# A change to a kernel

A Trainium2 kernel in Tile for eight cores. Each change is traced through the code before it is run; then its result is given, and at the end why.

## The inputs

From the reference program:

~~~python
kernel_name = 'mk_decoder_preln_d1_seqx_r8_5a46d4'
~~~

The reference program's inputs, by name, type and shape, before any split over the cores:

~~~text
x: bfloat16 [32, 128, 128]
ctx_1024: bfloat16 [32, 128, 128]
L0_attn_W_attn: bfloat16 [384, 128]
L0_attn_b_attn: bfloat16 [384]
L0_attn_W_proj: bfloat16 [128, 128]
L0_attn_b_proj: bfloat16 [128]
L0_xattn_Wk: bfloat16 [128, 128]
L0_xattn_Wv: bfloat16 [128, 128]
L0_xattn_bv: bfloat16 [128]
L0_xattn_Wq: bfloat16 [128, 128]
L0_xattn_bq: bfloat16 [128]
L0_xattn_Wo: bfloat16 [128, 128]
L0_xattn_bo: bfloat16 [128]
L0_ffn_router_w: bfloat16 [8, 128]
L0_ffn_w_gate: bfloat16 [8, 128, 256]
L0_ffn_w_up: bfloat16 [8, 128, 256]
L0_ffn_w_down: bfloat16 [8, 256, 128]
L0_ffn_sw_gate: bfloat16 [128, 256]
L0_ffn_sw_up: bfloat16 [128, 256]
L0_ffn_sw_down: bfloat16 [256, 128]
L0_ffn_gate_w: bfloat16 [1, 128]
~~~

## The kernel

This version passes the check below.

~~~python
import numpy as np
from contextlib import ExitStack
import concourse.bass as bass
import concourse.tile as tile
from concourse import mybir
from concourse.kernels.custom_comms.mesh import tile_mesh_allgather_device
F32 = mybir.dt.float32
I32 = mybir.dt.int32
BF = mybir.dt.bfloat16
FH = mybir.dt.float16
ALU = mybir.AluOpType
ACT = mybir.ActivationFunctionType
AX = mybir.AxisListType
ENG = mybir.EngineType
B, T, C, NH, HD, E, F = 4, 128, 128, 16, 8, 8, 256
G, GB = 2, 2
GT = GB * T
SC1 = float(1.0 / np.sqrt(HD))
SC2 = float(1.0 / np.sqrt(C))
LATE_ROUTER = 7000.0
BEFORE_SILU = 9000.0
RD_LO, RD_HI = 1e-30, 1e28
def input_shard_spec():
    s = (("core_a", "core_b", "hbm"), None, None)
    return {"x": s, "ctx_1024": s}
def _consts():
    d2 = np.arange(0, HD // 2, dtype=np.float32)
    theta = (1.0 / 10000.0 ** (2.0 * d2 / HD)).astype(np.float32)
    ang = np.einsum("n,d->nd", np.arange(1, T + 1, dtype=np.float32), theta)
    ang = np.concatenate([ang, ang], axis=-1)
    f = (np.cos(ang) + np.sin(ang)).astype(np.float32)
    frep = np.tile(f.T, (NH, 1)).astype(np.float32)
    perm = np.arange(T).reshape(T // 2, 2).T.reshape(-1)
    fq = np.zeros((128, 4, T), np.float32)
    for c in range(128):
        fq[c, (c % 32) // 8] = frep[c, perm]
    cf = np.concatenate([frep, fq.reshape(128, -1)], axis=1).astype(np.float32)
    sh = np.zeros((128, GB, 2, 128), np.float16)
    for b in range(GB):
        for j in range(2):
            for p in range(64):
                sh[64 * j + p, b, j, 64 * b + p] = 1.0
    return cf, sh.reshape(128, -1)
class Op:
    def __init__(self, eng, dur, fn, deps, uses):
        self.engs = eng if isinstance(eng, tuple) else (eng,)
        self.durs = dur if isinstance(dur, tuple) else (dur,)
        self.fns = fn if isinstance(fn, tuple) else (fn,)
        self.uses, self.deps = uses, list(dict.fromkeys(d for d in deps if d is not None))
        self.end = self.start = self.prio = None
        self.eng, self.dur, self.fn = self.engs[0], min(self.durs), self.fns[0]
class Psum:
    def __init__(self, pool, tag, shape, dt, name):
        self.args, self.tag, self.pool, self.t, self.users, self.held = (shape, dt, name), tag, pool, None, [], False
        self.last = None
    def __getitem__(self, key):
        if self.t is None:
            shape, dt, name = self.args
            self.t = self.pool.tile(shape, dt, name=name, tag=self.tag)
        return self.t[key]
class Plan:
    HOP = {"PE": 197.0, "ACT": 155.0, "DVE": 165.0, "POOL": 170.0, "DMA": 0.0}
    SAME = {"PE": 3.0, "ACT": 143.0, "DVE": 127.0, "POOL": 130.0, "DMA": 0.0}
    LOOK = 30.0
    SPARE = 1.5
    WARM_AT = 1500.0
    def __init__(self, slots):
        self.ops, self.slots = [], slots
        self.warm_end = self.warm_fn = None
    def op(self, eng, dur, fn, deps=(), uses=(), bias=0.0, after=0.0):
        o = Op(eng, dur, fn, list(deps), list(uses))
        o.bias, o.after, o.idx = bias, after, len(self.ops)
        for u in o.uses:
            u.users.append(o)
        self.ops.append(o)
        return o
    def order(self):
        ops = self.ops
        succ = {o: [] for o in ops}
        for o in ops:
            for d in o.deps:
                succ[d].append(o)
        def prio(o):
            if o.prio is None:
                o.prio = o.dur + max([self.HOP[o.eng] * 0.7 + prio(n) for n in succ[o]], default=0.0)
            return o.prio
        for o in ops:
            prio(o)
        free = {e: 0.0 for e in self.HOP}
        slot_free = {t: [0.0] * n for t, n in self.slots.items()}
        wait = {o: len(o.deps) for o in ops}
        ready, done, n_warm = [o for o in ops if not o.deps], [], 0
        if self.warm_end is not None:
            slot_free["d"].clear()
        while len(done) < len(ops) + n_warm:
            cands = {e: [] for e in free}
            for o in ready:
                t0 = o.after
                ok = True
                for u in o.uses:
                    if not u.held:
                        if not slot_free[u.tag]:
                            ok = False
                            break
                        t0 = max(t0, min(slot_free[u.tag]) + 200.0)
                if not ok:
                    continue
                opts = []
                banks = [u.last for u in o.uses if u.last is not None]
                for k, e in enumerate(o.engs):
                    t = max([t0, free[e]] + [d.end + (self.SAME[e] if d.eng == e else self.HOP[d.eng]) for d in o.deps]
                            + [d.end + (0.0 if d.eng == e else self.HOP[d.eng]) for d in banks])
                    opts.append((t + o.durs[k] + (self.SPARE * o.durs[k] if e == "DVE" else 0.0), t, k, e))
                end, t, k, e = min(opts)
                cands[e].append((t, o, k))
            best = None
            for e, cs in cands.items():
                if cs:
                    t0 = min(c[0] for c in cs)
                    t, o, k = max((c for c in cs if c[0] <= t0 + self.LOOK), key=lambda c: (c[1].prio + c[1].bias - c[0] + t0, -c[1].idx))
                    if best is None or t < best[0]:
                        best = (t, o, k)
            assert best is not None, "no instruction can be placed"
            t, o, k = best
            if o.engs[0] == "PE":
                if o is self.warm_end:
                    slot_free["d"].append(free["PE"])
                    self.warm_end = None
                while self.warm_end is not None:
                    start = max(free["PE"], self.WARM_AT)
                    w = Op("PE", 110.0 if start < 5000.0 else 70.0, self.warm_fn, [], [])
                    if start + w.dur + 60.0 > t:
                        break
                    w.start, w.end, w.idx = start, start + w.dur, -1
                    free["PE"] = w.end
                    done.append(w)
                    n_warm += 1
            o.eng, o.dur, o.fn = o.engs[k], o.durs[k], o.fns[k]
            o.start, o.end = t, t + o.dur
            if o.eng != "DMA":
                free[o.eng] = o.end
            for u in o.uses:
                u.last = o
                if not u.held:
                    u.held = True
                    slot_free[u.tag].remove(min(slot_free[u.tag]))
                if all(x.end is not None for x in u.users):
                    slot_free[u.tag].append(max(x.end for x in u.users))
            ready.remove(o)
            done.append(o)
            for n in succ[o]:
                wait[n] -= 1
                if wait[n] == 0:
                    ready.append(n)
        done.sort(key=lambda o: (o.start, o.idx))
        return done
def kernel(tc: tile.TileContext, ins: dict, outs: list) -> None:
    nc = tc.nc
    out = outs[0]
    cf_np, sh_np = _consts()
    cf_d = nc.inline_tensor(cf_np, name="const_f32")
    sh_d = nc.inline_tensor(sh_np, name="const_shift")
    V, S, PE, GP = nc.vector, nc.scalar, nc.tensor, nc.gpsimd
    with ExitStack() as es:
        P = es.enter_context(tc.tile_pool(name="persist", bufs=1))
        W = es.enter_context(tc.tile_pool(name="work", bufs=2))
        PM = es.enter_context(tc.psum_pool(name="ps_b", bufs=6))
        PA = es.enter_context(tc.psum_pool(name="ps_acc", bufs=1))
        PD = es.enter_context(tc.psum_pool(name="ps_warm", bufs=1))
        def load(eng, shape, dt, src, name):
            t = P.tile(shape, dt, name=name)
            eng.dma_start(out=t[:], in_=src)
            return t
        x_sb = P.tile([128, B, C], BF, name="x_sb")
        xv = ins["x"][:].rearrange("b t d -> t b d")
        nc.sync.dma_start(out=x_sb[:, 0:2, :], in_=xv[:, 0:2, :])
        wat = load(nc.scalar, [128, 3, C], BF, ins["L0_attn_W_attn"][:].rearrange("(g c) d -> c g d", g=3), "wat")
        S.preload_act_table_set("natural_log_exp_and_others")
        batt = load(nc.sync, [128, 3], BF, ins["L0_attn_b_attn"][:].rearrange("(g c) -> c g", g=3), "batt")
        ones = P.tile([128, 128], BF, name="ones")
        GP.memset(ones[:], 1.0)
        ih = P.tile([128, 128], FH, name="ih")
        ib = P.tile([128, 128], BF, name="ib")
        for dst in (ib, ih):
            GP.affine_select(out=dst[:], in_=ones[:], pattern=[[-1, 128]], compare_op=ALU.is_equal, fill=0.0,
                             base=0, channel_multiplier=1)
        cf = load(nc.sync, [128, 5 * T], F32, cf_d[:, :], "cf")
        nc.sync.dma_start(out=x_sb[:, 2:4, :], in_=xv[:, 2:4, :])
        ctx_sb = load(nc.gpsimd, [128, B, C], BF, ins["ctx_1024"][:].rearrange("b t d -> t b d"), "ctx_sb")
        wkx = load(nc.gpsimd, [128, C], BF, ins["L0_xattn_Wk"][:], "wkx")
        wqx = P.tile([128, C + 1], BF, name="wqx")
        nc.gpsimd.dma_start(out=wqx[:, 0:C], in_=ins["L0_xattn_Wq"][:])
        nc.sync.dma_start(out=wqx[:, C:C + 1], in_=ins["L0_xattn_bq"][:].unsqueeze(1))
        wox = load(nc.sync, [128, C], BF, ins["L0_xattn_Wo"][:], "wox")
        wvx = load(nc.sync, [128, C], BF, ins["L0_xattn_Wv"][:], "wvx")
        bvx = load(nc.sync, [128, 1], BF, ins["L0_xattn_bv"][:].unsqueeze(1), "bvx")
        wpr = load(nc.sync, [128, C], BF, ins["L0_attn_W_proj"][:], "wpr")
        borow = load(nc.sync, [1, C], BF, ins["L0_xattn_bo"][:].unsqueeze(0), "borow")
        bprow = load(nc.sync, [1, C], BF, ins["L0_attn_b_proj"][:].unsqueeze(0), "bprow")
        rw = P.tile([9, C], BF, name="rw")
        nc.sync.dma_start(out=rw[0:8, :], in_=ins["L0_ffn_router_w"][:])
        nc.sync.dma_start(out=rw[8:9, :], in_=ins["L0_ffn_gate_w"][:])
        wg = P.tile([128, 9, F], BF, name="wg")
        wu = P.tile([128, 9, F], BF, name="wu")
        wd = P.tile([128, 9, 2, C], BF, name="wd")
        nc.sync.dma_start(out=wg[:, 0:8, :], in_=ins["L0_ffn_w_gate"][:].rearrange("e d f -> d e f"))
        nc.sync.dma_start(out=wg[:, 8, :], in_=ins["L0_ffn_sw_gate"][:])
        nc.sync.dma_start(out=wu[:, 0:8, :], in_=ins["L0_ffn_w_up"][:].rearrange("e d f -> d e f"))
        nc.sync.dma_start(out=wu[:, 8, :], in_=ins["L0_ffn_sw_up"][:])
        nc.sync.dma_start(out=wd[:, 0:8, :, :], in_=ins["L0_ffn_w_down"][:].rearrange("e (k p) d -> p e k d", p=128))
        nc.sync.dma_start(out=wd[:, 8, :, :], in_=ins["L0_ffn_sw_down"][:].rearrange("(k p) d -> p k d", p=128))
        shf = load(nc.sync, [128, 2 * GB * C], FH, sh_d[:, :], "shf")
        pmat_t = P.tile([128, 2, T // 2], BF, name="pmat_t")
        GP.affine_select(out=pmat_t[:], in_=ones[:].rearrange("k (j p) -> k j p", j=2), pattern=[[-1, 2], [-2, T // 2]],
                         compare_op=ALU.is_equal, fill=0.0, base=0, channel_multiplier=1)
        tri_t = P.tile([128, 2, T // 2], BF, name="tri_t")
        GP.affine_select(out=tri_t[:], in_=ones[:].rearrange("k (j p) -> k j p", j=2), pattern=[[1, 2], [2, T // 2]],
                         compare_op=ALU.is_ge, fill=0.0, base=0, channel_multiplier=-1)
        pmat, tri = pmat_t[:].rearrange("k j p -> k (j p)"), tri_t[:].rearrange("k j p -> k (j p)")
        eps = P.tile([128, 1], F32, name="eps")
        V.memset(eps[:], 1e-5)
        vaug = P.tile([128, B, NH, HD + 1], FH, name="vaug")
        V.memset(vaug[:], 1.0)
        v2 = P.tile([128, B, C + 1], BF, name="v2")
        V.memset(v2[:], 1.0)
        onesb = ones
        frep, fq = cf[:, 0:T], cf[:, T:5 * T].rearrange("c (h t) -> c h t", h=4)
        def sb(shape, dt, name):
            return P.tile(shape, dt, name=name)
        def pm_(shape, dt, name):
            return Psum(PM, "b", shape, dt, name)
        PL = Plan({"b": 6, "y": 1, "d": 1})
        lean = [0.0]
        def op1(*a, **k):
            k["bias"] = k.get("bias", 0.0) + lean[0]
            return PL.op(*a, **k)
        op = op1
        dx = [op("DMA", 0, None, after=t) for t in (2450, 2450, 4600, 4600)]
        dwat = op("DMA", 0, None, after=3150)
        dcf = op("DMA", 0, None, after=4300)
        dctx = op("DMA", 0, None, after=5300)
        dw = op("DMA", 0, None, after=6300)
        drow = op("DMA", 0, None, after=7300)
        did = op("DMA", 0, None, after=3000)
        def norm(src, srcdep, dst, name, uses=(), eng="DVE", durs=(200, 223), newton=False):
            st, mv, rs = sb([128, 6], F32, "st" + name), sb([128, 2], F32, "mv" + name), sb([128, 1], F32, "rs" + name)
            a = op("DVE", durs[0], lambda: V.bn_stats(out=st[:], in_=src()), [srcdep], uses)
            m = a = op("DVE", 75, lambda: V.bn_aggr(out=mv[:], in_=st[:]), [a])
            if newton:
                ve, t = sb([128, 1], F32, "ve" + name), sb([128, 1], F32, "tn" + name)
                pl = lambda f, a: op("POOL", 148, f, [a], bias=-3000.0)
                a = pl(lambda: GP.tensor_scalar(out=ve[:], in0=mv[:, 1:2], scalar1=1e-5, scalar2=None, op0=ALU.add), a)
                a = pl(lambda: GP.tensor_scalar(out=rs[:].bitcast(I32), in0=ve[:].bitcast(I32), scalar1=-0.5, scalar2=1597463007.0,
                                                op0=ALU.mult, op1=ALU.add), a)
                for _ in range(3):
                    a = pl(lambda: GP.tensor_tensor(out=t[:], in0=rs[:], in1=rs[:], op=ALU.mult), a)
                    a = pl(lambda: GP.tensor_tensor(out=t[:], in0=t[:], in1=ve[:], op=ALU.mult), a)
                    a = pl(lambda: GP.tensor_scalar(out=t[:], in0=t[:], scalar1=-0.5, scalar2=1.5, op0=ALU.mult, op1=ALU.add), a)
                    a = pl(lambda: GP.tensor_tensor(out=rs[:], in0=rs[:], in1=t[:], op=ALU.mult), a)
            else:
                a = op("ACT", 188, lambda: S.activation(out=rs[:], in_=mv[:, 1:2], func=ACT.Ln, bias=eps[:]), [a])
                a = op("ACT", 94, lambda: S.activation(out=rs[:], in_=rs[:], func=ACT.Exp, scale=-0.5), [a])
                exps.append(a)
            E_ = V if eng == "DVE" else GP
            return op(eng, durs[1], lambda: E_.tensor_scalar(out=dst, in0=src(), scalar1=mv[:, 0:1], scalar2=rs[:], op0=ALU.subtract, op1=ALU.mult), [a, m], uses)
        def evac(dst, src, deps, uses, dur=(158, 131), **k):
            return op(("ACT", "DVE"), dur, (lambda: S.copy(out=dst, in_=src()), lambda: V.tensor_copy(out=dst, in_=src())), deps, uses, **k)
        def transp(dst, src, dep, name):
            tp = pm_([128, T], FH, "tp" + name)
            a = op("PE", 70, lambda: PE.transpose(tp[:], src, ih[:]), [dep, did], [tp])
            return evac(dst, lambda: tp[:], [a], [tp])
        exps, lates = [], []
        yb = [Psum(PA, "y", [128, NH, 16], F32, f"y{b}") for b in range(B)]
        wT_ps = pm_([128, 3, C], BF, "wT_ps")
        wT = sb([128, 4, C], BF, "wT")
        a = None
        for i in range(3):
            a = op("PE", 70, lambda i=i: PE.transpose(wT_ps[:, i, :], wat[:, i, :], ib[:]), [dwat, did], [wT_ps])
        owT = evac(wT[:, 0:3, :], lambda: wT_ps[:], [a], [wT_ps], (371, 460))
        qm, kT, xT = [sb([128, 4, T], FH, f"qm{b}") for b in range(B)], [sb([128, T], FH, f"kT{b}") for b in range(B)], [sb([128, T], FH, f"xT{b}") for b in range(B)]
        oq, ok_, ov_ = [None] * B, [None] * B, [None] * B
        def qkv(b):
            xn = sb([128, C], FH, f"xn1_{b}")
            pool = b >= 2
            a = norm(lambda: x_sb[:, b, :], dx[b], xn[:], f"a{b}", eng="POOL" if pool else "DVE", durs=(202, 763 if pool else 223))
            x_ = transp(xT[b][:], xn[:], a, f"a{b}")
            ps = pm_([128, 3, T], F32, f"qkv{b}")
            a = op("PE", 70, lambda: PE.matmul(ps[:, 1], lhsT=wT[:, 1, :], rhs=xT[b][:], start=True, stop=True), [x_, owT], [ps])
            a = op("PE", 70, lambda: PE.matmul(ps[:, 0], lhsT=wT[:, 0, :], rhs=xT[b][:].rearrange("c (p j) -> c j p", j=2), start=True, stop=True), [a], [ps])
            a = op("PE", 70, lambda: PE.matmul(ps[:, 2], lhsT=xT[b][:], rhs=wT[:, 2, :], start=True, stop=True), [a], [ps])
            ok_[b] = op("DVE", 263, lambda: V.scalar_tensor_tensor(out=kT[b][:], in0=ps[:, 1], scalar=batt[:, 1:2], in1=frep, op0=ALU.add, op1=ALU.mult), [a, dcf], [ps])
            oq[b] = op("DVE", 663, lambda: V.scalar_tensor_tensor(out=qm[b][:], in0=ps[:, 0].unsqueeze(1).to_broadcast([128, 4, T]), scalar=batt[:, 0:1], in1=fq,
                                                                  op0=ALU.add, op1=ALU.mult), [a, dcf], [ps])
            ov_[b] = evac(vaug[:, b, :, 0:HD], lambda: ps[:, 2].rearrange("k (h d) -> k h d", h=NH), [a], [ps], (158, 200))
        oav = [None] * B
        def attn(b):
            prev, spss, scores = [], [pm_([128, 4, T], F32, f"s{b}{j}") for j in range(4)], []
            for j0 in range(0, 4, 2):
                def score(j0=j0):
                    for j in (j0, j0 + 1):
                        PE.matmul(spss[j][:], lhsT=kT[b][32 * j:32 * j + 32, :], rhs=qm[b][32 * j:32 * j + 32, :, :], start=True, stop=True)
                scores += [op("PE", 260, score, [oq[b], ok_[b]], spss[j0:j0 + 2])] * 2
            for j in range(4):
                sps = spss[j]
                pt, pm = sb([128, 4, T], BF, f"pt{b}{j}"), sb([128, 4, T], BF, f"pm{b}{j}")
                a = op("ACT", 478, lambda sps=sps, pt=pt: S.activation(out=pt[:], in_=sps[:], func=ACT.Exp, scale=SC1), [scores[j]], [sps])
                exps.append(a)
                a = op(("POOL", "DVE"), (607, 335), (
                    lambda pt=pt, pm=pm: GP.affine_select(
                        out=pm[:].rearrange("k h (j p) -> k h j p", j=2), in_=pt[:].rearrange("k h (j p) -> k h j p", j=2),
                        pattern=[[0, 4], [1, 2], [2, T // 2]], compare_op=ALU.is_ge, fill=0.0, base=0, channel_multiplier=-1),
                    lambda pt=pt, pm=pm: V.tensor_tensor(out=pm[:], in0=pt[:], in1=tri.unsqueeze(1).to_broadcast([128, 4, T]), op=ALU.mult)), [a])
                def av(j=j, pm=pm):
                    for hh in range(4):
                        h = j * 4 + hh
                        PE.matmul(yb[b][:, h, 0:HD + 1], lhsT=pm[:, hh, :], rhs=vaug[:, b, h, :], start=True, stop=True)
                prev.append(op("PE", 110, av, [a, ov_[b]], [yb[b]]))
            oav[b] = prev
        bp4, mb, kpT = sb([1, C], BF, "bp4"), sb([128, 2 * C + 1], BF, "mb"), sb([128, B, T], FH, "kpT")
        ctxT, bk, rwT, bo = sb([128, B + 1, T], BF, "ctxT"), sb([128, B], F32, "bk"), sb([128, 9], BF, "rwT"), sb([128, C], F32, "bo")
        def prep():
            r = {}
            wps = pm_([128, C], BF, "wps")
            a = op("PE", 70, lambda: PE.transpose(wps[:], wpr[:], ib[:]), [dw], [wps])
            r["wp"] = a = evac(wT[:, 3, :], lambda: wps[:], [a], [wps])
            bps = pm_([1, C], F32, "bps")
            a = op("PE", 70, lambda: PE.matmul(bps[:], lhsT=batt[:, 2:3], rhs=wT[:, 3, :], start=True, stop=False), [a], [bps])
            a = op("PE", 70, lambda: PE.matmul(bps[:], lhsT=ones[0:1, 0:1], rhs=bprow[:], start=False, stop=True), [a, drow], [bps])
            r["bp"] = evac(bp4[:], lambda: bps[:], [a], [bps], (158, 198))
            ctp = pm_([128, B + 1, T], BF, "ctp")
            def tps():
                for b in range(B):
                    PE.transpose(ctp[:, b, :], ctx_sb[:, b, :], ib[:])
                PE.transpose(ctp[:, B, :], wox[:], ib[:])
            a = op("PE", 320, tps, [dctx, dw], [ctp])
            oc = evac(ctxT[:], lambda: ctp[:], [a], [ctp], (584, 750))
            mps = pm_([128, 2 * C + 1], F32, "mps")
            a = op("PE", 70, lambda: PE.matmul(mps[:, 0:C + 1], lhsT=wkx[:], rhs=wqx[:], start=True, stop=True), [dw], [mps])
            a = op("PE", 70, lambda: PE.matmul(mps[:, C + 1:2 * C + 1], lhsT=wvx[:], rhs=ctxT[:, B, :], start=True, stop=True), [oc, a], [mps])
            om = evac(mb[:], lambda: mps[:], [a], [mps], (290, 332))
            b2s = pm_([128, C], F32, "b2s")
            a = op("PE", 70, lambda: PE.matmul(b2s[:], lhsT=bvx[:].to_broadcast([128, 128]), rhs=ctxT[:, B, :], start=True, stop=False), [oc], [b2s])
            a = op("PE", 70, lambda: PE.matmul(b2s[:], lhsT=ones[0:1, :], rhs=borow[:], start=False, stop=True), [a, drow], [b2s])
            ob = evac(bo[:], lambda: b2s[:], [a], [b2s], (158, 198))
            kps = pm_([128, B, T], F32, "kps")
            a = op("PE", 240, lambda: PE.matmul(kps[:], lhsT=mb[:, 0:C], rhs=ctxT[:, 0:B, :], start=True, stop=True), [om], [kps])
            r["k"] = evac(kpT[:], lambda: kps[:], [a], [kps], (478, 602))
            v2ps = pm_([128, B, C], F32, "v2ps")
            def vm():
                for b in range(B):
                    PE.matmul(v2ps[:, b, :], lhsT=ctxT[:, b, :], rhs=mb[:, C + 1:2 * C + 1], start=True, stop=True)
            a = op("PE", 240, vm, [om], [v2ps])
            r["v"] = op("DVE", 602, lambda: V.tensor_tensor(out=v2[:, :, 0:C], in0=v2ps[:], in1=bo[:].unsqueeze(1).to_broadcast([128, B, C]), op=ALU.add), [a, ob], [v2ps])
            bkps = pm_([128, B + 8], F32, "bkps")
            def bm():
                for b in range(B):
                    PE.matmul(bkps[:, b:b + 1], lhsT=ctxT[:, b, :], rhs=mb[:, C:C + 1], start=True, stop=True)
            a = op("PE", 110, bm, [om], [bkps])
            r["bk"] = op("DVE", 69, lambda: V.tensor_scalar(out=bk[:], in0=bkps[:, 0:B], scalar1=SC2, scalar2=None, op0=ALU.mult), [a], [bkps])
            rwp = pm_([128, 16], BF, "rwp")
            a = op("PE", 91, lambda: PE.transpose(rwp[:, 0:9], rw[:], ib[0:9, 0:9]), [drow], [rwp])
            r["rw"] = op("DVE", 69, lambda: V.tensor_copy(out=rwT[:], in_=rwp[:, 0:9]), [a], [rwp])
            return r
        x2 = [sb([128, C], F32, f"x2_{b}") for b in range(B)]
        x2h = [sb([128, C], FH, f"x2h_{b}") for b in range(B)]
        xn3 = [sb([128, C], FH, f"xn3_{b}") for b in range(B)]
        n3T = [sb([128, GB, T], FH, f"n3T_{g}") for g in range(G)]
        D = [sb([128, 9, T], FH, f"D_{b}") for b in range(B)]
        rds = [sb([128, GB, NH + 1], F32, f"rds_{g}") for g in range(G)]
        ch = [{} for _ in range(B)]
        y_, yT_, x1_, xn2_, n2T_, p2_, cw_ = ([sb([128] + sh, dt, f"{n}{b}") for b in range(B)] for n, sh, dt in (
            ("y", [NH, HD], FH), ("yT", [T], FH), ("x1", [C], F32), ("xn2", [C], FH), ("n2T", [T], FH), ("p2", [T], BF), ("cw", [9], FH)))
        mx_, nm_, ez_, dn_, kp_, tl_, gt_ = ([sb([128, w], F32, f"{n}{b}") for b in range(B)] for n, w in (
            ("mx", 8), ("nm", 1), ("ez", 9), ("dn", 2), ("keep", 8), ("tl", 8), ("gt", 1)))
        def chain(b, r):
            g, i, late, c = b // GB, b % GB, b >= GB, ch[b]
            y, yT, x1, xn2, n2T, p2, cw = y_[b], yT_[b], x1_[b], xn2_[b], n2T_[b], p2_[b], cw_[b]
            mx, nm, ez, dn, keep, tl, gt = mx_[b], nm_[b], ez_[b], dn_[b], kp_[b], tl_[b], gt_[b]
            rd = rds[g][:, i, 0:NH]
            a = op("DVE", 165, lambda: V.reciprocal(out=rd, in_=yb[b][:, :, HD]), oav[b], [yb[b]])
            a = op("DVE", 202, lambda: V.tensor_tensor(out=y[:], in0=yb[b][:, :, 0:HD], in1=rd.unsqueeze(2).to_broadcast([128, NH, HD]), op=ALU.mult), [a], [yb[b]])
            x1p = pm_([128, C], F32, f"x1p{b}")
            t = transp(yT[:], y[:].rearrange("q h d -> q (h d)"), a, f"y{b}")
            def res():
                PE.matmul(x1p[:], lhsT=pmat, rhs=x_sb[:, b, :], start=True, stop=False)
                PE.matmul(x1p[:], lhsT=ones[0:1, 0:T], rhs=bp4[:], start=False, stop=False)
            a = op("PE", 125, res, [a, r["bp"]], [x1p])
            a = op("PE", 70, lambda: PE.matmul(x1p[:], lhsT=yT[:], rhs=wT[:, 3, :], start=False, stop=True), [t, a], [x1p])
            n = norm(lambda: x1p[:], a, xn2[:], f"b{b}", [x1p], durs=(198, 319))
            ox1 = evac(x1[:], lambda: x1p[:], [a], [x1p], (158, 198))
            a = transp(n2T[:], xn2[:], n, f"b{b}")
            s2 = pm_([128, T], F32, f"s2_{b}")
            a = op("PE", 70, lambda: PE.matmul(s2[:], lhsT=kpT[:, b, :], rhs=n2T[:], start=True, stop=True), [a, r["k"]], [s2])
            a = op("ACT", 251, lambda: S.activation(out=p2[:], in_=s2[:], func=ACT.Exp, bias=bk[:, b:b + 1], scale=SC2), [a, r["bk"]], [s2])
            exps.append(a)
            o2 = pm_([128, C + 1], F32, f"o2_{b}")
            a = op("PE", 70, lambda: PE.matmul(o2[:], lhsT=p2[:], rhs=v2[:, b, :], start=True, stop=True), [a, r["v"]], [o2])
            rd2 = rds[g][:, i, NH:NH + 1]
            c["rd"] = a = op("DVE", 71, lambda: V.reciprocal(out=rd2, in_=o2[:, C:C + 1]), [a], [o2])
            a = op("DVE", 263, lambda: V.scalar_tensor_tensor(out=x2[b][:], in0=o2[:, 0:C], scalar=rd2, in1=x1[:], op0=ALU.mult, op1=ALU.add), [a, ox1], [o2])
            lean[0] += LATE_ROUTER if late else 0.0
            c["x2h"] = op(("POOL", "ACT"), (230, 170), (lambda: GP.tensor_copy(out=x2h[b][:], in_=x2[b][:]), lambda: S.copy(out=x2h[b][:], in_=x2[b][:])), [a])
            c["xn3"] = a = norm(lambda: x2[b][:], a, xn3[b][:], f"c{b}", durs=(202, 256), newton=b == 3)
            c["n3T"] = a = transp(n3T[g][:, i, :], xn3[b][:], a, f"c{b}")
            lg = pm_([128, 16], F32, f"lg{b}")
            l = op("PE", 20, lambda: PE.matmul(lg[:, 0:9], lhsT=n3T[g][:, i, :], rhs=rwT[:], start=True, stop=True), [a, r["rw"]], [lg])
            m = op("DVE", 73, lambda: V.max(out=mx[:], in_=lg[:, 0:8]), [l], [lg])
            if late:
                a = op("DVE", 70, lambda: V.tensor_scalar(out=nm[:], in0=mx[:, 0:1], scalar1=-0.5, scalar2=None, op0=ALU.mult), [m])
                h = op("ACT", 60, lambda: S.activation(out=gt[:], in_=lg[:, 8:9], func=ACT.Tanh, scale=0.5), [l], [lg])
                a = op("ACT", 151, lambda: S.activation(out=tl[:], in_=lg[:, 0:8], func=ACT.Tanh, scale=0.5, bias=nm[:]), [a], [lg])
                lates.extend([h, a])
                k = op("DVE", 70, lambda: V.tensor_scalar(out=keep[:], in0=tl[:], scalar1=-1.0, scalar2=1.0, op0=ALU.mult, op1=ALU.add), [a])
                k = op("DVE", 75, lambda: V.reciprocal(out=keep[:], in_=keep[:]), [k])
                a = op("DVE", 75, lambda: V.scalar_tensor_tensor(out=ez[:, 0:8], in0=tl[:], scalar=1.0, in1=keep[:], op0=ALU.add, op1=ALU.mult), [k])
                h = op("DVE", 70, lambda: V.tensor_scalar(out=cw[:, 8:9], in0=gt[:], scalar1=0.5, scalar2=0.5, op0=ALU.mult, op1=ALU.add), [h])
            else:
                a = op("DVE", 70, lambda: V.tensor_scalar(out=nm[:], in0=mx[:, 0:1], scalar1=-1.0, scalar2=None, op0=ALU.mult), [m])
                h = op("ACT", 60, lambda: S.activation(out=ez[:, 8:9], in_=lg[:, 8:9], func=ACT.Exp, scale=-1.0), [l], [lg])
                a = op("ACT", 151, lambda: S.activation(out=ez[:, 0:8], in_=lg[:, 0:8], func=ACT.Exp, bias=nm[:]), [a], [lg])
                exps.extend([h, a])
                h = op("DVE", 69, lambda: V.tensor_scalar(out=dn[:, 1:2], in0=ez[:, 8:9], scalar1=1.0, scalar2=None, op0=ALU.add), [h])
                h = op("DVE", 75, lambda: V.reciprocal(out=gt[:], in_=dn[:, 1:2]), [h])
                h = op("DVE", 69, lambda: V.tensor_copy(out=cw[:, 8:9], in_=gt[:]), [h])
            s = op("DVE", 77, lambda: V.tensor_reduce(out=dn[:, 0:1], in_=ez[:, 0:8], axis=AX.X, op=ALU.add), [a])
            k = op("DVE", 138, lambda: V.scalar_tensor_tensor(out=keep[:], in0=lg[:, 0:8], scalar=mx[:, 1:2], in1=ez[:, 0:8], op0=ALU.is_ge, op1=ALU.mult), [a], [lg])
            s = op("DVE", 75, lambda: V.reciprocal(out=dn[:, 0:1], in_=dn[:, 0:1]), [s])
            a = op("DVE", 100, lambda: V.tensor_scalar(out=cw[:, 0:8], in0=keep[:], scalar1=dn[:, 0:1], scalar2=None, op0=ALU.mult), [k, s])
            c["D"] = []
            for lo in range(0, 9, 2):
                hi = min(lo + 2, 9)
                def dv(lo=lo, hi=hi):
                    for e in range(lo, hi):
                        V.tensor_scalar(out=D[b][:, e, :], in0=ih[:], scalar1=cw[:, e:e + 1], scalar2=None, op0=ALU.mult)
                c["D"].append(op(("POOL", "DVE"), (351 if hi - lo == 2 else 220, 163 * (hi - lo)), (lambda lo=lo, hi=hi: GP.affine_select(
                    out=D[b][:, lo:hi, :], in_=cw[:, lo:hi].unsqueeze(2).to_broadcast([128, hi - lo, T]), pattern=[[0, hi - lo], [-1, T]],
                    compare_op=ALU.is_equal, fill=0.0, base=0, channel_multiplier=1), dv), [a, h]))
        def ffn_parts(g, accv, n3, x3, Dv):
            def res():
                for b in range(GB):
                    for j in range(2):
                        PE.matmul(accv[:, j, :], lhsT=shf[:, (2 * b + j) * 128:(2 * b + j + 1) * 128], rhs=x2h[g * GB + b][:],
                                  start=(b == 0 and j == 0), stop=False, skip_group_check=True)
            def gate(e, gp):
                for k in range(2):
                    PE.matmul(gp[:, k, :], lhsT=wg[:, e, k * 128:(k + 1) * 128], rhs=n3T[g][:].rearrange("c b (j p) -> c j b p", j=2), start=True, stop=True)
            def xp(e0, ne, xps):
                for b in range(GB):
                    PE.matmul(xps[:, 0:ne, b, :], lhsT=xn3[g * GB + b][:], rhs=D[g * GB + b][:, e0:e0 + ne, :], start=True, stop=True)
            def upm(e, i, up, xc):
                for k in range(2):
                    PE.matmul(up[:, k, :], lhsT=wu[:, e, k * 128:(k + 1) * 128], rhs=xc[:, i, :].rearrange("c (b j p) -> c j b p", b=GB, j=2), start=True, stop=True)
            def down(e, hT):
                for j in range(2):
                    for k in range(2):
                        PE.matmul(accv[:, j, :], lhsT=hT[:, k, 128 * j:128 * j + 128], rhs=wd[:, e, k, :], start=False, stop=(e == 8 and k == 1), skip_group_check=True)
            return res, gate, xp, upm, down
        acc = [Psum(*((PA, "y"), (PD, "d"))[g], [128, 2, C], F32, f"acc{g}") for g in range(G)]
        sg = [[sb([128, 2, GT], BF, f"sg{g}{e}") for e in range(9)] for g in range(G)]
        hT = [[sb([128, 2, GT], BF, f"hT{g}{e}") for e in range(9)] for g in range(G)]
        xc = [[sb([128, 2, GT], FH, f"xc{g}{p}") for p in range(5)] for g in range(G)]
        osg = [[None] * 9 for _ in range(G)]
        table, down_, first_gate = [], [None] * G, []
        def gates(g, es):
            _, gate, _, _, _ = ffn_parts(g, acc[g], None, None, None)
            deps = [ch[g * GB + b].get("n3T") for b in range(GB)] if op is op1 else []
            for e in es:
                gp = Psum(PM, "b", [128, 2, GT], F32, f"gp{g}{e}")
                a = op("PE", 270, lambda e=e, gp=gp: gate(e, gp), deps + (table if g or e > 1 else []), [gp])
                first_gate.append(a)
                osg[g][e] = op("ACT", 478, lambda e=e, gp=gp: S.activation(out=sg[g][e][:], in_=gp[:], func=ACT.Silu), [a] + table, [gp])
        def experts(g):
            res, _, xp, upm, down = ffn_parts(g, acc[g], None, None, None)
            first = op is op1
            cs = [ch[g * GB + b] for b in range(GB)]
            last = op("PE", 270, res, [c["x2h"] for c in cs] if first else [], [acc[g]])
            for e0 in range(0, 9, 2):
                ne = min(2, 9 - e0)
                xps = pm_([128, 2, GB, T], F32, f"xps{g}{e0}")
                a = op("PE", 270, lambda e0=e0, ne=ne, xps=xps: xp(e0, ne, xps),
                       [c["D"][e0 // 2] for c in cs] + [c["xn3"] for c in cs] if first else [], [xps])
                x_ = evac(xc[g][e0 // 2][:, 0:ne], lambda ne=ne, xps=xps: xps[:, 0:ne].rearrange("p e b t -> p e (b t)"), [a], [xps], (478, 602) if ne == 2 else (291, 335))
                for i in range(ne):
                    e = e0 + i
                    up = pm_([128, 2, GT], F32, f"up{g}{e}")
                    a = op("PE", 270, lambda e=e, i=i, up=up: upm(e, i, up, xc[g][e // 2]), [x_] + (table if g or e else []), [up])
                    a = op("DVE", 602, lambda e=e, up=up: V.tensor_tensor(out=hT[g][e][:], in0=up[:], in1=sg[g][e][:], op=ALU.mult), [a, osg[g][e]], [up])
                    last = op("PE", 270, lambda e=e: down(e, hT[g][e]), [a, last], [acc[g]])
            down_[g] = last
        flm, fle, fli = sb([128, 2], F32, "flm"), sb([128, 8, 2], F32, "fle"), sb([1, 1], I32, "fli")
        def flags():
            n = GB * (NH + 1)
            ok, okb = sb([128, G, n], F32, "ok"), sb([128, G, n], BF, "okb")
            lo = {"bias": -3e4}
            a = op("POOL", 60, lambda: GP.memset(flm[:], 0.0), **lo)
            last = []
            for g in range(G):
                dv = rds[g][:].rearrange("p b n -> p (b n)")
                a = op("DVE", 86, lambda g=g, dv=dv: V.tensor_scalar(out=ok[:, g], in0=dv, scalar1=RD_LO, scalar2=None, op0=ALU.is_ge), [ch[g * GB + b]["rd"] for b in range(GB)], **lo)
                last.append(op("DVE", 104, lambda g=g, dv=dv: V.scalar_tensor_tensor(out=okb[:, g], in0=dv, scalar=RD_HI, in1=ok[:, g], op0=ALU.is_le, op1=ALU.mult), [a], **lo))
            cnt = pm_([128, G * n], F32, "cnt")
            a = op("PE", 60, lambda: PE.matmul(cnt[:], lhsT=ones[:], rhs=okb[:].rearrange("p g n -> p (g n)"), start=True, stop=True), last, [cnt], **lo)
            a = op("DVE", 130, lambda: V.tensor_reduce(out=flm[:, 0:1], in_=cnt[:], axis=AX.X, op=ALU.add), [a], [cnt], **lo)
            return op("POOL", 100, lambda: tile_mesh_allgather_device(tc, fle[:], flm[:], "R p f -> S p R f", replica_groups=[list(range(8))]), [a] + [d for c in ch for d in c["D"] + [c["x2h"]]])
        def flag_read():
            tot = sb([1, 1], F32, "tot")
            V.tensor_reduce(out=tot[:], in_=fle[0:1, :, 0], axis=AX.X, op=ALU.add)
            V.tensor_scalar(out=fli[:], in0=tot[:], scalar1=8.0 * 128 * G * GB * (NH + 1) - 0.5, scalar2=None, op0=ALU.is_lt)
        def exact_group(g):
            for b in range(g * GB, g * GB + GB):
                yx = PM.tile([128, NH, 16], F32, name="yx", tag="b")
                tps = PM.tile([128, T], BF, name="tps", tag="b")
                PE.transpose(tps[:], tri, ib[:])
                neg = W.tile([128, T], F32, name="neg", tag="neg")
                V.tensor_scalar(out=neg[:], in0=tps[:], scalar1=-1.0, scalar2=1e30, op0=ALU.add, op1=ALU.mult)
                for j in range(4):
                    sps = PM.tile([128, 4, T], F32, name="spx", tag="b")
                    for h in range(4):
                        PE.matmul(sps[:, h, :], lhsT=qm[b][32 * j:32 * j + 32, h, :], rhs=kT[b][32 * j:32 * j + 32, :], start=True, stop=True)
                    sm = W.tile([128, 4, T], F32, name="sm", tag="sm", bufs=1)
                    V.tensor_tensor(out=sm[:], in0=sps[:], in1=neg[:].unsqueeze(1).to_broadcast([128, 4, T]), op=ALU.add)
                    mxx = W.tile([128, 4], F32, name="mxx", tag="mxx")
                    V.tensor_reduce(out=mxx[:], in_=sm[:], axis=AX.X, op=ALU.max)
                    V.tensor_tensor(out=sm[:], in0=sm[:], in1=mxx[:].unsqueeze(2).to_broadcast([128, 4, T]), op=ALU.subtract)
                    pt = W.tile([128, 4, T], BF, name="ptx", tag="ptx")
                    S.activation(out=pt[:], in_=sm[:], func=ACT.Exp, scale=SC1)
                    tpx = PM.tile([128, 4, T], BF, name="tpx", tag="b")
                    for hh in range(4):
                        PE.transpose(tpx[:, hh, :], pt[:, hh, :], ib[:])
                    pm = W.tile([128, 4, T], BF, name="pmx", tag="pmx")
                    V.tensor_copy(out=pm[:], in_=tpx[:])
                    for hh in range(4):
                        h = j * 4 + hh
                        PE.matmul(yx[:, h, 0:HD + 1], lhsT=pm[:, hh, :], rhs=vaug[:, b, h, :], start=True, stop=True)
                i = b % GB
                rd = W.tile([128, NH], F32, name="rd", tag="rd")
                V.reciprocal(out=rd[:], in_=yx[:, :, HD])
                V.tensor_tensor(out=y_[b][:], in0=yx[:, :, 0:HD], in1=rd[:].unsqueeze(2).to_broadcast([128, NH, HD]), op=ALU.mult)
                def tr(dst, src):
                    tp = PM.tile([128, T], FH, name="tpe", tag="b")
                    PE.transpose(tp[:], src, ih[:])
                    V.tensor_copy(out=dst, in_=tp[:])
                def nrm(dst, src):
                    st, mv, rs = (W.tile([128, w], F32, name="e" + n, tag="e" + n) for n, w in (("st", 6), ("mv", 2), ("rs", 1)))
                    V.bn_stats(out=st[:], in_=src)
                    V.bn_aggr(out=mv[:], in_=st[:])
                    S.activation(out=rs[:], in_=mv[:, 1:2], func=ACT.Ln, bias=eps[:])
                    S.activation(out=rs[:], in_=rs[:], func=ACT.Exp, scale=-0.5)
                    V.tensor_scalar(out=dst, in0=src, scalar1=mv[:, 0:1], scalar2=rs[:], op0=ALU.subtract, op1=ALU.mult)
                tr(yT_[b][:], y_[b][:].rearrange("q h d -> q (h d)"))
                x1p = PM.tile([128, C], F32, name="x1pe", tag="b")
                PE.matmul(x1p[:], lhsT=pmat, rhs=x_sb[:, b, :], start=True, stop=False)
                PE.matmul(x1p[:], lhsT=ones[0:1, 0:T], rhs=bp4[:], start=False, stop=False)
                PE.matmul(x1p[:], lhsT=yT_[b][:], rhs=wT[:, 3, :], start=False, stop=True)
                nrm(xn2_[b][:], x1p[:])
                S.copy(out=x1_[b][:], in_=x1p[:])
                tr(n2T_[b][:], xn2_[b][:])
                s2 = PM.tile([128, T], F32, name="s2e", tag="b")
                PE.matmul(s2[:], lhsT=n2T_[b][:], rhs=kpT[:, b, :], start=True, stop=False)
                PE.matmul(s2[:], lhsT=mb[:, C:C + 1].to_broadcast([128, T]), rhs=ctxT[:, b, :], start=False, stop=True)
                m2 = W.tile([128, 1], F32, name="m2", tag="m2")
                V.tensor_reduce(out=m2[:], in_=s2[:], axis=AX.X, op=ALU.max)
                V.tensor_scalar(out=m2[:], in0=m2[:], scalar1=-SC2, scalar2=None, op0=ALU.mult)
                pq = W.tile([128, T], BF, name="pq", tag="pq")
                S.activation(out=pq[:], in_=s2[:], func=ACT.Exp, bias=m2[:], scale=SC2)
                pqT = PM.tile([128, T], BF, name="pqT", tag="b")
                PE.transpose(pqT[:], pq[:], ib[:])
                V.tensor_copy(out=p2_[b][:], in_=pqT[:])
                o2 = PM.tile([128, C + 1], F32, name="o2e", tag="b")
                PE.matmul(o2[:], lhsT=p2_[b][:], rhs=v2[:, b, :], start=True, stop=True)
                rd2 = W.tile([128, 1], F32, name="rd2", tag="rd2")
                V.reciprocal(out=rd2[:], in_=o2[:, C:C + 1])
                V.scalar_tensor_tensor(out=x2[b][:], in0=o2[:, 0:C], scalar=rd2[:], in1=x1_[b][:], op0=ALU.mult, op1=ALU.add)
                V.tensor_copy(out=x2h[b][:], in_=x2[b][:])
                nrm(xn3[b][:], x2[b][:])
                tr(n3T[g][:, i, :], xn3[b][:])
                lg = PM.tile([128, 16], F32, name="lge", tag="b")
                mx, nm, ez, dn, keep, cw = mx_[b], nm_[b], ez_[b], dn_[b], kp_[b], cw_[b]
                PE.matmul(lg[:, 0:9], lhsT=n3T[g][:, i, :], rhs=rwT[:], start=True, stop=True)
                V.max(out=mx[:], in_=lg[:, 0:8])
                V.tensor_scalar(out=nm[:], in0=mx[:, 0:1], scalar1=-1.0, scalar2=None, op0=ALU.mult)
                S.activation(out=ez[:, 0:8], in_=lg[:, 0:8], func=ACT.Exp, bias=nm[:])
                S.activation(out=ez[:, 8:9], in_=lg[:, 8:9], func=ACT.Exp, scale=-1.0)
                V.tensor_scalar(out=dn[:, 1:2], in0=ez[:, 8:9], scalar1=1.0, scalar2=None, op0=ALU.add)
                V.tensor_reduce(out=dn[:, 0:1], in_=ez[:, 0:8], axis=AX.X, op=ALU.add)
                V.reciprocal(out=dn[:], in_=dn[:])
                V.scalar_tensor_tensor(out=keep[:], in0=lg[:, 0:8], scalar=mx[:, 1:2], in1=ez[:, 0:8], op0=ALU.is_ge, op1=ALU.mult)
                V.tensor_scalar(out=cw[:, 0:8], in0=keep[:], scalar1=dn[:, 0:1], scalar2=None, op0=ALU.mult)
                V.tensor_copy(out=cw[:, 8:9], in_=dn[:, 1:2])
                for e in range(9):
                    V.tensor_scalar(out=D[b][:, e, :], in0=ih[:], scalar1=cw[:, e:e + 1], scalar2=None, op0=ALU.mult)
            res, gate, xp, upm, down = ffn_parts(g, acc[g], None, None, None)
            res()
            for e in range(9):
                gp = PM.tile([128, 2, GT], F32, name="gpe", tag="b")
                gate(e, gp)
                sge = W.tile([128, 2, GT], BF, name="sge", tag="sge")
                S.activation(out=sge[:], in_=gp[:], func=ACT.Silu)
                xps = PM.tile([128, 2, GB, T], F32, name="xpe", tag="b")
                xp(e, 1, xps)
                xce = W.tile([128, 1, GT], FH, name="xce", tag="xce")
                V.tensor_copy(out=xce[:], in_=xps[:, 0:1].rearrange("p e b t -> p e (b t)"))
                up = PM.tile([128, 2, GT], F32, name="upe", tag="b")
                upm(e, 0, up, xce)
                he = W.tile([128, 2, GT], BF, name="he", tag="he")
                V.tensor_tensor(out=he[:], in0=up[:], in1=sge[:], op=ALU.mult)
                down(e, he)
        mine = [sb([128, 2, C], BF, f"mine{g}") for g in range(G)]
        every = [sb([128, 8, GT], BF, f"every{g}") for g in range(G)]
        def send(g):
            tile_mesh_allgather_device(tc, every[g][:], mine[g][:].rearrange("p j d -> p (j d)"), "R p f -> S p R f", replica_groups=[list(range(8))])
            ov = out[:].rearrange("(r g b) t d -> g r (b t d)", r=8, g=G)[g].rearrange("r (p f) -> p r f", p=128)
            for i, eng in enumerate((nc.sync, nc.sync if g == 0 else nc.scalar)):
                eng.dma_start(out=ov[:, 4 * i:4 * i + 4, :], in_=every[g][:, 4 * i:4 * i + 4, :])
        for b in range(B):
            lean[0] = 600.0 * (B - 1 - b)
            qkv(b)
            attn(b)
        lean[0] = 5000.0
        r = prep()
        for b in range(B):
            lean[0] = 600.0 * (B - 1 - b)
            chain(b, r)
        lean[0] = 0.0
        table.append(op("ACT", 1283, lambda: S.preload_act_table_set("silu_and_others"), exps))
        for o in lates:
            o.deps.append(table[0])
        early, todo = set(), list(exps)
        while todo:
            o = todo.pop()
            if o not in early:
                early.add(o)
                o.bias += BEFORE_SILU
                todo += o.deps
        lean[0] = 6000.0
        gates(0, range(9))
        experts(0)
        lean[0] = 0.0
        gates(1, range(9))
        experts(1)
        exch = [flags()]
        d = op("DVE", 335, lambda: V.tensor_copy(out=mine[0][:], in_=acc[0][:]), [down_[0]], [acc[0]], bias=1e5)
        exch.append(op("POOL", 100, lambda: send(0), [d, exch[0]]))
        d = [op("DVE", 200, lambda: V.tensor_copy(out=mine[1][:, 0, :], in_=acc[1][:, 0, :]), [down_[1]], [acc[1]]),
             op("ACT", 200, lambda: S.copy(out=mine[1][:, 1, :], in_=acc[1][:, 1, :]), [down_[1]], [acc[1]])]
        exch.append(op("POOL", 100, lambda: send(1), d + [exch[1]]))
        wps_ = PD.tile([128, 128], F32, name="warm", tag="d")
        PL.warm_fn = lambda: PE.matmul(wps_[:], lhsT=ones[:], rhs=ones[:], start=True, stop=True)
        PL.warm_end = first_gate[0]
        seq = PL.order()
        cut = seq.index(exch[0])
        assert all(o.eng != "POOL" or o in exch for o in seq[cut:])
        with tc.manual_schedule(engines={ENG.PE, ENG.Activation, ENG.DVE, ENG.Pool}):
            for o in seq[:cut]:
                if o.fn is not None:
                    o.fn()
        with tc.manual_schedule(engines={ENG.PE, ENG.Activation, ENG.DVE}):
            for o in seq[cut:]:
                if o.fn is not None:
                    o.fn()
        flag_read()
        bad = nc.values_load(fli[:], engines=[ENG.PE, ENG.Activation, ENG.DVE, ENG.Pool, ENG.SP])
        with tc.If(bad > 0, preferred_fallthrough_block=False):
            for g in range(G):
                exact_group(g)
                V.tensor_copy(out=mine[g][:], in_=acc[g][:])
                send(g)
~~~

## The check

Each version is built for the chip and then run in the instruction-level simulator with its race detector on. The run must end, and the outputs must be finite and agree with the reference within bounds. A version can fail by a data race, a semaphore race, a deadlock, NaN or inf, wrong values, a read of memory that it has not written, or a refusal by the build. The simulator fills memory that was never written with NaN and refuses most reads of bytes that still belong to an earlier tile. Tile gives a tile its slot at its first write; tiles of one tag take their slots in the order in which the code first writes them, while other ready work may be reordered; a deadlock over slots is found when the kernel is built.

## Change 1, to the kernel above

~~~diff
--- before.py
+++ after.py
@@ -439,8 +439,8 @@
             def res():
                 for b in range(GB):
                     for j in range(2):
-                        PE.matmul(accv[:, j, :], lhsT=shf[:, (2 * b + j) * 128:(2 * b + j + 1) * 128], rhs=x2h[g * GB + b][:],
-                                  start=(b == 0 and j == 0), stop=False, skip_group_check=True)
+                        PE.matmul(accv[j][:, j, :], lhsT=shf[:, (2 * b + j) * 128:(2 * b + j + 1) * 128], rhs=x2h[g * GB + b][:],
+                                  start=(b == 0 and (j == 0 or accv[1] is not accv[0])), stop=False, skip_group_check=True)
             def gate(e, gp):
                 for k in range(2):
                     PE.matmul(gp[:, k, :], lhsT=wg[:, e, k * 128:(k + 1) * 128], rhs=n3T[g][:].rearrange("c b (j p) -> c j b p", j=2), start=True, stop=True)
@@ -450,12 +450,12 @@
             def upm(e, i, up, xc):
                 for k in range(2):
                     PE.matmul(up[:, k, :], lhsT=wu[:, e, k * 128:(k + 1) * 128], rhs=xc[:, i, :].rearrange("c (b j p) -> c j b p", b=GB, j=2), start=True, stop=True)
-            def down(e, hT):
-                for j in range(2):
+            def down(e, hT, js=(0, 1)):
+                for j in js:
                     for k in range(2):
-                        PE.matmul(accv[:, j, :], lhsT=hT[:, k, 128 * j:128 * j + 128], rhs=wd[:, e, k, :], start=False, stop=(e == 8 and k == 1), skip_group_check=True)
+                        PE.matmul(accv[j][:, j, :], lhsT=hT[:, k, 128 * j:128 * j + 128], rhs=wd[:, e, k, :], start=False, stop=(e == 8 and k == 1), skip_group_check=True)
             return res, gate, xp, upm, down
-        acc = [Psum(*((PA, "y"), (PD, "d"))[g], [128, 2, C], F32, f"acc{g}") for g in range(G)]
+        acc = [[Psum(PA, "y", [128, 2, C], F32, "acc0")] * 2, [Psum(PD, "d", [128, 2, C], F32, "acc10"), Psum(PA, "y", [128, 2, C], F32, "acc11")]]
         sg = [[sb([128, 2, GT], BF, f"sg{g}{e}") for e in range(9)] for g in range(G)]
         hT = [[sb([128, 2, GT], BF, f"hT{g}{e}") for e in range(9)] for g in range(G)]
         xc = [[sb([128, 2, GT], FH, f"xc{g}{p}") for p in range(5)] for g in range(G)]
@@ -473,7 +473,7 @@
             res, _, xp, upm, down = ffn_parts(g, acc[g], None, None, None)
             first = op is op1
             cs = [ch[g * GB + b] for b in range(GB)]
-            last = op("PE", 270, res, [c["x2h"] for c in cs] if first else [], [acc[g]])
+            last = op("PE", 270, res, [c["x2h"] for c in cs] if first else [], list(dict.fromkeys(acc[g])))
             for e0 in range(0, 9, 2):
                 ne = min(2, 9 - e0)
                 xps = pm_([128, 2, GB, T], F32, f"xps{g}{e0}")
@@ -485,8 +485,11 @@
                     up = pm_([128, 2, GT], F32, f"up{g}{e}")
                     a = op("PE", 270, lambda e=e, i=i, up=up: upm(e, i, up, xc[g][e // 2]), [x_] + (table if g or e else []), [up])
                     a = op("DVE", 602, lambda e=e, up=up: V.tensor_tensor(out=hT[g][e][:], in0=up[:], in1=sg[g][e][:], op=ALU.mult), [a, osg[g][e]], [up])
-                    last = op("PE", 270, lambda e=e: down(e, hT[g][e]), [a, last], [acc[g]])
-            down_[g] = last
+                    if g and e == 8:
+                        down_[g] = [op("PE", 135, lambda e=e, j=j: down(e, hT[g][e], (j,)), [a, last], [acc[g][j]]) for j in range(2)]
+                    else:
+                        last = op("PE", 270, lambda e=e: down(e, hT[g][e]), [a, last], list(dict.fromkeys(acc[g])))
+                        down_[g] = [last] * 2
         flm, fle, fli = sb([128, 2], F32, "flm"), sb([128, 8, 2], F32, "fle"), sb([1, 1], I32, "fli")
         def flags():
             n = GB * (NH + 1)
@@ -506,6 +509,7 @@
             tot = sb([1, 1], F32, "tot")
             V.tensor_reduce(out=tot[:], in_=fle[0:1, :, 0], axis=AX.X, op=ALU.add)
             V.tensor_scalar(out=fli[:], in0=tot[:], scalar1=8.0 * 128 * G * GB * (NH + 1) - 0.5, scalar2=None, op0=ALU.is_lt)
+        mine = [sb([128, 2, C], BF, f"mine{g}") for g in range(G)]
         def exact_group(g):
             for b in range(g * GB, g * GB + GB):
                 yx = PM.tile([128, NH, 16], F32, name="yx", tag="b")
@@ -589,7 +593,8 @@
                 V.tensor_copy(out=cw[:, 8:9], in_=dn[:, 1:2])
                 for e in range(9):
                     V.tensor_scalar(out=D[b][:, e, :], in0=ih[:], scalar1=cw[:, e:e + 1], scalar2=None, op0=ALU.mult)
-            res, gate, xp, upm, down = ffn_parts(g, acc[g], None, None, None)
+            accx = PM.tile([128, 2, C], F32, name="accx", tag="b")
+            res, gate, xp, upm, down = ffn_parts(g, [accx, accx], None, None, None)
             res()
             for e in range(9):
                 gp = PM.tile([128, 2, GT], F32, name="gpe", tag="b")
@@ -605,7 +610,7 @@
                 he = W.tile([128, 2, GT], BF, name="he", tag="he")
                 V.tensor_tensor(out=he[:], in0=up[:], in1=sge[:], op=ALU.mult)
                 down(e, he)
-        mine = [sb([128, 2, C], BF, f"mine{g}") for g in range(G)]
+            V.tensor_copy(out=mine[g][:], in_=accx[:])
         every = [sb([128, 8, GT], BF, f"every{g}") for g in range(G)]
         def send(g):
             tile_mesh_allgather_device(tc, every[g][:], mine[g][:].rearrange("p j d -> p (j d)"), "R p f -> S p R f", replica_groups=[list(range(8))])
@@ -639,10 +644,10 @@
         gates(1, range(9))
         experts(1)
         exch = [flags()]
-        d = op("DVE", 335, lambda: V.tensor_copy(out=mine[0][:], in_=acc[0][:]), [down_[0]], [acc[0]], bias=1e5)
+        d = op("DVE", 335, lambda: V.tensor_copy(out=mine[0][:], in_=acc[0][0][:]), down_[0], [acc[0][0]], bias=1e5)
         exch.append(op("POOL", 100, lambda: send(0), [d, exch[0]]))
-        d = [op("DVE", 200, lambda: V.tensor_copy(out=mine[1][:, 0, :], in_=acc[1][:, 0, :]), [down_[1]], [acc[1]]),
-             op("ACT", 200, lambda: S.copy(out=mine[1][:, 1, :], in_=acc[1][:, 1, :]), [down_[1]], [acc[1]])]
+        d = [op("ACT", 158, lambda: S.copy(out=mine[1][:, 0, :], in_=acc[1][0][:, 0, :]), [down_[1][0]], [acc[1][0]]),
+             op("DVE", 200, lambda: V.tensor_copy(out=mine[1][:, 1, :], in_=acc[1][1][:, 1, :]), [down_[1][1]], [acc[1][1]])]
         exch.append(op("POOL", 100, lambda: send(1), d + [exch[1]]))
         wps_ = PD.tile([128, 128], F32, name="warm", tag="d")
         PL.warm_fn = lambda: PE.matmul(wps_[:], lhsT=ones[:], rhs=ones[:], start=True, stop=True)
@@ -663,5 +668,4 @@
         with tc.If(bad > 0, preferred_fallthrough_block=False):
             for g in range(G):
                 exact_group(g)
-                V.tensor_copy(out=mine[g][:], in_=acc[g][:])
                 send(g)
~~~

### Trace

1. The diff, hunk by hunk.
 - `res`: writes `accv[j][:, j, :]`; `start` depends on whether the two accumulators are one object.
 - `down`: takes `js`, indexes `accv[j]`.
 - `acc`: group 0 is one Psum of tag "y", listed twice; group 1 is "acc10" of tag "d" and "acc11" of tag "y".
 - `experts`: deduplicated uses; for group 1, expert 8 becomes two PE ops, one per j; `down_[g]` becomes a list.
 - `mine` is defined earlier. `exact_group` accumulates in a new PM tile `accx` (tag "b") and copies it to `mine[g]` itself.
 - Final copies: group 1 half 0 goes to ACT from acc10, half 1 to DVE from acc11.
 - The copy in the `If` loop is removed.

2. Accumulation flags. Does each bank get exactly one clearing matmul? Group 0: `accv[1] is accv[0]`, so only b=0, j=0 has start. It clears the bank's bits; b=0, j=1 finds clear bits in columns 128..255 and overwrites; b=1 adds. Group 1: the objects differ, so b=0, j=0 starts bank "d" and b=0, j=1 starts bank "y". The Trainium skill's PSUM page says a first matmul clears the whole 2 KiB bank over the written quadrants; here no other live group shares either bank. `accx` passes `[accx, accx]` and behaves as group 0. Every `down` has `start=False`. Sums stay right.

3. Coverage. acc10 is written only in columns 0..127 of its [128, 2, 128] tile and acc11 only in the other half. The reads are `acc[1][0][:, 0, :]` and `acc[1][1][:, 1, :]`, exactly the written halves. `mine[1]` gets both halves before `send(1)`, whose deps are `d + [exch[1]]`. `accx` is written in both halves by `res` before `accx[:]` is read.

4. Last expert. For g=1, e=8: two ops with `deps [a, last]`, where `last` is down of e=7, and `j=j` bound by default argument. Each runs k=0,1 on its own j. `down_[1][0]` feeds the ACT copy and `down_[1][1]` the DVE copy. Can ACT read bank "d" while PE writes j=1? That write goes to bank "y", a different bank, so there is no collision. For g=0, `down_[0]` is `[last] * 2`, passed as deps and deduplicated by `list(dict.fromkeys(...))`, so the wait count is 1.

5. Slot "y" has one buffer and now serves yb0..yb3, acc0 and acc11. Can the plan stall? `res` of group 1 needs x2h of b=2 and 3, hence yb2 and yb3 finished. So acc11 cannot precede any yb. It contends only with acc0. With acc0 first: acc0's users are res, nine downs and the copy to `mine[0]`; the line `if all(x.end is not None for x in u.users)` frees "y" after the copy, which has bias 1e5. None of these depends on group 1's accumulator. Group 1's gates, xps and ups meanwhile take "b" slots freed by evacuation into persistent `sg`, `xc`, `hT`, so nothing holds "b" while waiting for "y". With acc11 first: its downs and two copies need nothing of acc0, since only `send(1)` waits for `exch[1]`. Either order completes.

6. Could acc0 now seize "y" before yb3? That would be fatal: acc0's downs need `osg`, which needs `table`, which needs chain(3)'s exps. The contest is on PE between `res(0)` with bias 6000 and `av` of b=3 with `BEFORE_SILU` 9000. Splitting the last down lowers priority along the group 1 tail by about 135. Ops before `table` shift by at most about that, nearly uniformly, against margins of thousands. Durations and deps before the gates are unchanged, so the early plan should stay as in the passing version. This is an estimate; the planner's whole run is not computed by hand.

7. Slot "d". It is emptied by `slot_free["d"].clear()` and refilled when `warm_end` is placed, so acc10 cannot precede the last warm matmul. `res(1)` takes "d" and "y" together, each checked in the `uses` loop; they are different tags, so there is no double take. Its start is at least the copy's end plus 200, and emission is sorted by start, so the copy that releases acc0 is written ahead of the matmul that first writes acc11. Tile then has the release before the request, and engine orders agree with one timeline, so no cycle arises.

8. The `assert` on POOL after `cut`: every POOL op is an ancestor of the flags op through D, x2h or the memset of `flm`, except the sends, which are in `exch`. The new ACT and DVE copies are not POOL. It holds.

9. The exceptional path. Is acc[g] still touched there? No: `ffn_parts(g, [accx, accx], ...)`, and the old copy is removed, which matters since acc0's bank has been handed to acc11. `accx` occupies one of six "b" slots through nine experts, each using gpe, xpe and upe. Live need is at most four. Slots come from a free pool, not by strict rotation; yx likewise stays live over six later tiles in its own j loop. gpe is released by Silu, xpe by a copy, upe by the multiply; none waits for a later "b" tile. Group 1's yx follows accx's final copy without a cycle.

10. Names and operands. `mine` exists before `exact_group` is called; its copy is at function level after the expert loop, ahead of `send(g)`. ACT reads fp32 PSUM and writes bf16 SBUF, which is legal; DVE does the same. Banks: 6 + 1 + 1 = 8, unchanged. SBUF totals are unchanged, as `mine` only moved.

11. Weighing. No fault follows from the printed lines. The riskiest new access is the first write of acc11 into the bank that acc0 occupied; it is closed by the copy of acc0 being a registered user that must end before "y" is freed, and by emission in start order. The remaining risk is a planner stall over "y", judged unlikely in step 6. The forecast is that the version passes.

Verdict before the run: it passes the check (chance of passing: 85 in 100).

### Result

The version passed the check.

## Why change 1 passed

A near version deadlocked:

~~~text
concourse.bass_interp.DeadlockException: Deadlock detected!
Tile acc11_1181 (needed by I-1182, InstMatmult from kernel.py::442) is waiting for a slot of tag 'y' of pool 'ps_acc' (bufs=1); all of that tag's slots are held by acc0_843.
If the tiles on a line above must be live at the same time, raise bufs= for their tag or give some of them another tag.
Core 0, ins I-1183, InstMatmult from kernel.py::442 deadlocked waiting for instruction I-1182, InstMatmult from kernel.py::442 to start in instruction I-1183
Core 0, ins I-1184, InstMatmult from kernel.py::442 deadlocked waiting for instruction I-1183, InstMatmult from kernel.py::442 to start in instruction I-1184
[cut]
~~~

From that version to this one:

~~~diff
--- before.py
+++ after.py
@@ -441,5 +441,5 @@
                     for j in range(2):
                         PE.matmul(accv[j][:, j, :], lhsT=shf[:, (2 * b + j) * 128:(2 * b + j + 1) * 128], rhs=x2h[g * GB + b][:],
-                                  start=(b == 0 and j == 0), stop=False, skip_group_check=True)
+                                  start=(b == 0 and (j == 0 or accv[1] is not accv[0])), stop=False, skip_group_check=True)
             def gate(e, gp):
                 for k in range(2):
@@ -510,4 +510,5 @@
             V.tensor_reduce(out=tot[:], in_=fle[0:1, :, 0], axis=AX.X, op=ALU.add)
             V.tensor_scalar(out=fli[:], in0=tot[:], scalar1=8.0 * 128 * G * GB * (NH + 1) - 0.5, scalar2=None, op0=ALU.is_lt)
+        mine = [sb([128, 2, C], BF, f"mine{g}") for g in range(G)]
         def exact_group(g):
             for b in range(g * GB, g * GB + GB):
@@ -593,5 +594,6 @@
                 for e in range(9):
                     V.tensor_scalar(out=D[b][:, e, :], in0=ih[:], scalar1=cw[:, e:e + 1], scalar2=None, op0=ALU.mult)
-            res, gate, xp, upm, down = ffn_parts(g, acc[g], None, None, None)
+            accx = PM.tile([128, 2, C], F32, name="accx", tag="b")
+            res, gate, xp, upm, down = ffn_parts(g, [accx, accx], None, None, None)
             res()
             for e in range(9):
@@ -609,5 +611,5 @@
                 V.tensor_tensor(out=he[:], in0=up[:], in1=sge[:], op=ALU.mult)
                 down(e, he)
-        mine = [sb([128, 2, C], BF, f"mine{g}") for g in range(G)]
+            V.tensor_copy(out=mine[g][:], in_=accx[:])
         every = [sb([128, 8, GT], BF, f"every{g}") for g in range(G)]
         def send(g):
@@ -667,5 +669,3 @@
             for g in range(G):
                 exact_group(g)
-                for j in range(2):
-                    V.tensor_copy(out=mine[g][:, j, :], in_=acc[g][j][:, j, :])
                 send(g)
~~~

The easiest place to break was the "y" slot of pool `ps_acc`, which has `bufs=1` and must now pass from acc0 to acc11. Under Tile's rule, a tile's release depends on all its accessors, and the accessors inside `tc.If` count too, because they are part of the kernel.

In the near version `exact_group` still called `ffn_parts(g, acc[g], ...)`, and the loop after it read `acc[g][j]`. For g=0 those uses stand after the first write of acc11. acc0 could then not be released before acc11 needed the slot. The message says so: acc11_1181, needed by a matmul of `res`, waits for 'y', "held by acc0_843".

This version gives the exceptional path its own `accx` with tag "b" and copies it to `mine[g]` inside `exact_group`. The last use of acc0 is now the DVE copy to `mine[0]`. The plan frees "y" after that copy, and it depends on nothing of acc11.

The kernel before the change kept acc[g] in that path safely. acc0 was the last tile of "y" and acc1 the last of "d", so no later tile waited for them.

The near version also left acc11's first matmul without `start`. Its deadlock came first, so that effect is not run. Here `accv[1] is not accv[0]` supplies the start.

On a chip. No chip run of this version is shown, and a pass in the simulator leaves that open.

The trace in hindsight. The forecast was right. Step 9 decided it: it asked whether acc[g] is still touched in the exceptional path and closed it with `accx` and the removed copy. It spoke of a bank already handed over; the message shows the slot would not have been released at all.

Step 8 is false: "or the memset of `flm`". That op's `a` is overwritten in the loop, so it is no ancestor of the flags op; it has no deps and is ready from the start. Step 9's count of six is right: yx takes its slot at its first write, after spx and tpx of the first trip, so spx and tpx of the three later trips follow it. Step 5's reason for "So acc11 cannot precede any yb" is incomplete: x2h of b=2 and 3 puts only yb2 and yb3 first; yb0 and yb1 come first because `res(1)` takes "d" and "y" together, and "d" is refilled only when `warm_end`, the first gate, is placed, which needs n3T of b=0 and 1.

Step 6 rested on an estimate of the planner. The pass settles that the plan completes, that its Pool `assert` holds, and that "y" does not stall.

To carry over. When a second tile is put on a one-slot tag, look for every later access to the first tile in the whole kernel, conditional fallback paths included, since any of them keeps the slot from being released. Also check that the new bank gets its own first matmul with `start`.
